# A change to a kernel

A Trainium2 kernel in raw Bass. Each change is traced through the code before it is run; then its result is given, and at the end why.

## The inputs

From the reference program:

~~~python
kernel_name = 'mk_cond_seq_d4_seqx_r4_4664d1'
~~~

The reference program's inputs, by name, type and shape:

~~~text
x: float32 [16, 256, 256]
condB_dt: float32 [16]
itok_B_0_15: int32 [16]
condB_t: float32 [16]
itok_B_34_63: int32 [16]
fside_Bx16xSxS_0: float32 [16, 16, 256, 256]
mask_Bx1xSxS_bk0: bool [16, 1, 256, 256]
L0_cond_A_grid: float32 [2, 256, 256]
L0_cond_B_grid: float32 [3, 256, 256]
L1_cond_down_W: float32 [64, 256]
L1_cond_down_b: float32 [64]
L1_cond_up_W: float32 [256, 64]
L1_cond_up_b: float32 [256]
L1_cond_expert_W: float32 [16, 64, 64]
L1_cond_expert_b: float32 [16, 64]
L1_cond_domain_emb: float32 [16, 64]
L1_cond_ln_gamma: float32 [256]
L1_cond_ln_beta: float32 [256]
L2_cond_W1: float32 [128, 512]
L2_cond_b1: float32 [512]
L2_cond_W2: float32 [512, 512]
L2_cond_b2: float32 [512]
L2_cond_Wsc: float32 [512, 256]
L2_cond_bsc: float32 [256]
L2_cond_Wsh: float32 [512, 256]
L2_cond_bsh: float32 [256]
L2_cond_gamma: float32 [256, 256]
L2_cond_beta: float32 [256, 256]
L2_cond_W_in: float32 [256, 256]
L2_cond_b_in: float32 [256]
L2_cond_W_out: float32 [256, 256]
L2_cond_b_out: float32 [256]
L3_cond_W_ada: float32 [256, 512]
L3_cond_b_ada: float32 [512]
L3_cond_Wq: float32 [256, 256]
L3_cond_bq: float32 [256]
L3_cond_Wk: float32 [256, 256]
L3_cond_bk: float32 [256]
L3_cond_Wv: float32 [256, 256]
L3_cond_bv: float32 [256]
L3_cond_Wo: float32 [256, 256]
L3_cond_bo: float32 [256]
L3_cond_W1: float32 [256, 1024]
L3_cond_b1: float32 [1024]
L3_cond_W2: float32 [1024, 256]
L3_cond_b2: float32 [256]
L3_cond_g2: float32 [256]
L3_cond_beta2: float32 [256]
~~~

## The kernel

This version passes the check below. Parts that the changes do not touch are left out, as marked.

~~~python
from contextlib import ExitStack
import numpy as np
import concourse.bass as bass
from concourse import mybir
ALU = mybir.AluOpType
ACT = mybir.ActivationFunctionType
AXX = mybir.AxisListType.X
F32 = mybir.dt.float32
BF16 = mybir.dt.bfloat16
I32 = mybir.dt.int32
U8 = mybir.dt.uint8
P = 128
B, S, D = 16, 256, 256
PAIRS = B // 2
H, DH = 16, 16
A, E = 64, 16
EROW = 32
FF = 1024
FB = FF // P
C4 = 512
NC = 10
EPS = 1e-5
NEG = -1.0e30
BIG = 3.0e38
PAIR_W = 3 * DH
BATCH = 4
TILE = 32
CH = 2
NCH = 2 * H // CH
RING = 4
LEAD = 1
HEADS = 2 * H
Q_PART = [2, 1, 0, 1, 0, 0]
K_PART = [0, 1, 2, 0, 1, 0]
Q_PLACE = [2 - part for part in Q_PART]
STACK_RUNS = [(0, 3), (3, 2), (5, 1)]
STACK = len(Q_PART) * DH
MAGIC = 12582912.0
# ... lines 39 to 41 left out
(C_SCALE, C_SHIFT, C_ONESC, C_SHIFT3, C_DT, C_EB) = (0, 2, 4, 6, 8, 9)
LINKS = {"front": 60, "back": 4, "pool": 8, "pool_back": 2}
LOOP = (2, PAIRS - 1)
LAG_T, LAG_V = 2, 3
SLOTS = HEADS
AT = {"ctx_spread": (21, 38), "ctx": (20, 36), "ctx_scale": (20, 36), "wo": (21, 37), "x5": (22, 38),
# ... lines 48 to 59 left out
SP_AT = {"front": (0, 7), "small": (2, 10), "stacks": (2, 10), "mask": 6}
END = 2 * SLOTS
STEPS = FB // 2
GROUP = 8
GROUPS = HEADS // GROUP
BATCHES = HEADS // BATCH
ORDER = [0, 2, 4, 6, 1, 3, 5, 7]
PR = 2
SIG = 1.702
def wait_alone(eng, sem, value):
    eng.wait_ge(sem, value)
    eng.nop(nofuse=True)
def window(ap, offset, dims):
    first = list(ap.ap[0])
    return bass.AP(ap.tensor, ap.offset + offset, [first] + [list(d) for d in dims])
def adapter_to_attention_kernel(nc, i, out):
    with ExitStack() as keep:
        def sb(name, shape, dt=F32):
            return keep.enter_context(nc.sbuf_tensor(name, shape, dt))
        def sem(name):
            return keep.enter_context(nc.semaphore(name))
        ident = sb("ident", [P, P])
        identb = sb("identb", [P, P], BF16)
        mean_mat = sb("mean_mat", [P, P])
        half_neg = sb("half_neg", [P, 4])
        gradT = sb("gradT", [P, 2, S])
        lapT = sb("lapT", [P, 2, S])
        gA0, gB0, gB1, gB2, gU, gW = (sb(n, [P, 2, D]) for n in ("gA0", "gB0", "gB1", "gB2h", "gU", "gW"))
        edge1 = sb("edge1", [P, 2, 8])
        edge3 = sb("edge3", [P, 2, 8])
        downT = sb("downT", [P, 2, A])
        down_b = sb("down_b", [A, 1])
        upT = sb("upT", [A, D])
        gammaT = sb("gammaT", [P, 2, S])
        betaT = sb("betaT", [P, 2, S])
        w_in = sb("w_in", [P, 2, D])
        w_out = sb("w_out", [P, 2, D])
        wq, wk, wv, wo = (sb(n, [P, 2, D]) for n in ("wq", "wk", "wv", "wo"))
        w1 = sb("w1", [P, 2, FF])
        w2 = sb("w2", [P, FB, D])
        b_in, bq, bk, g2, beta2 = (sb(n, [P, 2]) for n in ("b_in", "bq", "bk", "g2", "beta2"))
        b1 = sb("b1", [P, FB])
        b1s = sb("b1s", [P, FB])
        up_b, ln_g, ln_b, b_out, bv, bo, b2 = (
            sb(n, [P, D]) for n in ("up_b", "ln_g", "ln_b", "b_out", "bv", "bo", "b2"))
        cond = sb("cond", [P, B, NC])
        sel_dram = nc.dram_tensor("sel_dram", [B, A, A], F32, kind="Internal").ap()
        part_dram = nc.dram_tensor("part_dram", [2, 2, 3, D, S], BF16, kind="Internal").ap()
        w_loaded = sem("w_loaded")
        scaled = sem("scaled")
        ones_set = sem("ones_set")
        WEIGHT_LOADS = [
            (gradT, "gradT"), (lapT, "lapT"), (downT, "downT"), (w_in, "L2_cond_W_in"),
            (w_out, "L2_cond_W_out"), (wq, "L3_cond_Wq"), (wk, "L3_cond_Wk"), (wv, "L3_cond_Wv"),
            (wo, "L3_cond_Wo"), (w1, "L3_cond_W1"), (w2, "L3_cond_W2"), (gammaT, "gammaT"),
            (betaT, "betaT"),
        ]
        COLUMN_LOADS = [(b_in, "L2_cond_b_in"), (bk, "L3_cond_bk"), (g2, "L3_cond_g2"),
                        (beta2, "L3_cond_beta2"), (b1, "L3_cond_b1")]
        ROW_LOADS = [(up_b, "L1_cond_up_b"), (ln_g, "L1_cond_ln_gamma"), (ln_b, "L1_cond_ln_beta"),
                     (b_out, "L2_cond_b_out"), (bv, "L3_cond_bv"), (bo, "L3_cond_bo"),
                     (b2, "L3_cond_b2")]
        N_LOADS = len(WEIGHT_LOADS) + len(COLUMN_LOADS) + len(ROW_LOADS) + 3
        setup(nc, i, locals())
        F = sb("F", [P, 4, D])
        bufs = sb("front", [P, 2, 9, 2, D])
        p_a0, p_b0, p_b1, p_b2, p_u, p_w, X1, X3, x1 = ([bufs[:, b, n] for b in range(2)] for n in range(9))
        x1T = p_a0
        hidT = [t[0:A, 0, :] for t in p_b0]
        expT = [t[0:A, 1, :] for t in p_b0]
        res1 = p_b1
        xs = p_b2
        x2 = p_u
        x2T = p_a0
        yT = p_w
        zT = X1
        x2b = X3
        x3 = x1
        xn3 = p_b1
        qkf = [p_a0, p_b0]
        rest = [p_b2, p_u]
        part_room = [bufs[:, b, 5:8].rearrange("p n t s -> p (n t s)").bitcast(BF16) for b in range(2)]
        parts = [[part_room[b][:, w * 6 * D:(w + 1) * 6 * D].rearrange("p (j n) -> p j n", j=3) for b in range(2)]
                 for w in range(2)]
        ew = sb("ew", [A, 2, A])
        cp = sb("cp", [P, 2, NC])
        qs = sb("q_stack", [P, H * 2 * S], BF16)
        ks = sb("k_stack", [P, H * 2 * S], BF16)
        stacks = [t[0:STACK, :].rearrange("p (h n) -> p h n", h=H) for t in (qs, ks)]
        ffT = sb("ffT", [P, FB, S])
        x4T = sb("x4T", [P, 2, 2 * S])
        V = sb("V", [P, 4, H // 2, PAIR_W])
        bias = sb("bias", [P, RING, CH * 2, S])
        mask_raw = sb("mask_raw", [P, 4, S], U8)
        mask_add = sb("mask_add", [P, 4, S], BF16)
        nmax = sb("nmax", [P, HEADS, 2])
        Pr = sb("Pr", [P, PR, 2, S])
        PT = sb("PT", [P, BATCH, 2, S])
# ... lines 158 to 177 left out
        G, SP_, TP = (keep.enter_context(nc.psum_tensor(n, [P, 2, 512], F32))
                      for n in ("G", "scores_ps", "PT_ps"))
        CP, FP = (keep.enter_context(nc.psum_tensor(n, [P, 512], F32)) for n in ("ctx_ps", "ff_ps"))
        Gt = G[:, :, :].rearrange("p c (t n) -> p (c t) n", t=2)
        GF = [G[:, b, :].rearrange("p (c s) -> p c s", c=2) for b in range(2)]
        Ft = FP[:, :].rearrange("p (t n) -> p t n", t=2)
        f_loaded, cond_loaded, ew_loaded = (
            [sem(f"{n}{b}") for b in range(2)] for n in ("f_loaded", "cond_loaded", "ew_loaded"))
# ... lines 186 to 190 left out
        down_mm, hid_ok, exp_mm, expT_ok, up_mm, res1_ok = (
            sem(n) for n in ("down_mm", "hid_ok", "exp_mm", "expT_ok", "up_mm", "res1_ok"))
# ... lines 193 to 215 left out
        sel_in = sel_dram.rearrange("(i b) a o -> i a b o", b=2)
# ... lines 217 to 219 left out
        def bc(ap, n):
            return window(ap, 0, [[0, n], list(ap.ap[1])])
        block = keep.enter_context(nc.Block())
        def run(eng, begin, head, front, back):
            def turn(j, first=False, second=False, last=False):
                begin(j)
                for n in range(SLOTS):
                    head(j, n, not first)
                    if not first and not second:
                        back(j - 2, n + 2 * SLOTS)
                    if not first:
                        back(j - 1, n + SLOTS)
                    back(j, n)
                    front(j, n + SLOTS)
                    if not last:
                        front(j + 1, n)
            begin(-1)
            for n in range(SLOTS):
                front(0, n)
            turn(0, first=True)
            turn(1, second=True)
            with eng.Fori(LOOP[0], LOOP[1]) as j:
                turn(j)
            turn(PAIRS - 1, last=True)
            begin(PAIRS)
            for n in range(END):
                head(PAIRS - 1, n + HEADS, True)
                back(PAIRS - 2, n + 2 * SLOTS)
                back(PAIRS - 1, n + SLOTS)
        def seqs(step, n):
            return [b for b in range(2) if AT[step][b] == n]
        def pieces(step, n):
            return [(b, m) for b in range(2) for m in range(len(AT[step][b])) if AT[step][b][m] == n]
        def later(j):
            return not isinstance(j, int) or j > 0
        def head_at(n):
            b, slot = divmod(n, H)
            return b, slot // GROUP * GROUP + ORDER[slot % GROUP]
        def lagged(j, n, lag, with_back):
            if n >= lag:
                return (j, n - lag) if n - lag < HEADS else None
            return (j - 1, n - lag + HEADS) if with_back else None
        class Links:
            def __init__(self, eng, name):
                self.eng, self.name = eng, name
                self.before, self.n, self.loop = 0, 0, False
            def begin(self, j):
                if self.loop:
                    assert self.n == LINKS[self.name], (self.name, self.n)
                self.before += self.n * (LOOP[1] - LOOP[0] if self.loop else 1)
                self.n, self.loop, self.base = 0, not isinstance(j, int), self.before
                if self.loop:
                    self.base = j * LINKS[self.name] + (self.before - LOOP[0] * LINKS[self.name])
            def __call__(self, ins, alone=False):
                self.n += 1
                ins.then_inc(done[self.name], 1)
                value = self.base + self.n
                if alone:
                    wait_alone(self.eng, done[self.name], value)
                else:
                    self.eng.wait_ge(done[self.name], value)
        @block.sync
        def _(sp):
            def load_front(j, b):
                sp.dma_start(F[:, 2 * b:2 * b + 2, :], x_in[j, :, 2 * b:2 * b + 2, :]).then_inc(f_loaded[b], 16)
            def load_small(j, b):
                sp.dma_start(cp[:, b, :], cond_in[:, j, b, :]).then_inc(cond_loaded[b], 16)
                sp.dma_start(ew[:, b, :], sel_in[j, :, b, :]).then_inc(ew_loaded[b], 16)
            def load_mask(j):
                sp.dma_start(mask_raw[:, :, :], mask_in[j]).then_inc(mask_loaded, 16)
            def load_stacks(j, b):
                wait_alone(sp, part_written[b], (j + 1) * 32)
                for w, order in enumerate((Q_PLACE, K_PART)):
                    for s, count in STACK_RUNS:
                        src = part_in[w, b, order[s] * DH:(order[s] + count) * DH]
                        sp.dma_start(stacks[w][s * DH:(s + count) * DH, :, b * S:(b + 1) * S], src
                                     ).then_inc(stack_loaded[b], 16)
            def turn(j, first, last):
                for c in range(NCH):
                    for b in range(2):
                        if c == SP_AT["front"][b] and not last:
                            wait_alone(sp, x1_pre, LEAD + 2 * j + b + 1)
                            load_front(j + 1, b)
                        if c == SP_AT["small"][b] and not last:
                            wait_alone(sp, x4T_ok, LEAD + 2 * j + b + 1)
                            load_small(j + 1, b)
                        if c == SP_AT["stacks"][b]:
                            if not first:
                                wait_alone(sp, score_mm, (j - 1) * HEADS + (b + 1) * H)
                            load_stacks(j, b)
                    if c == SP_AT["mask"] and not last:
                        wait_alone(sp, mask_ok, 2 * (j + 1))
                        load_mask(j + 1)
                    if not first or c >= RING:
                        wait_alone(sp, prob_ok, LEAD + j * HEADS + CH * (c - RING + 1))
                    for n in range(CH):
                        b, h = head_at(CH * c + n)
                        sp.dma_start(bias[:, c % RING, 2 * n:2 * n + 2, :],
                                     side_in[j, :, 2 * (b * H + h):2 * (b * H + h) + 2, :]
                                     ).then_inc(bias_loaded[c % RING], 16)
            for b in range(2):
                load_front(0, b)
                load_small(0, b)
            load_mask(0)
            turn(0, True, False)
            with sp.Fori(1, PAIRS - 1) as j:
                turn(j, False, False)
            turn(PAIRS - 1, False, True)
        @block.gpsimd
        def _(pool):
            link_f, link_b = Links(pool, "pool"), Links(pool, "pool_back")
            def begin(j):
                link_f.begin(j)
                link_b.begin(j)
            def next_mask(j, b):
                pool.wait_ge(mask_loaded, (j + 1) * 16)
                if later(j):
                    pool.wait_ge(score_mm, (j - 1) * HEADS + (b + 1) * H)
                pool.nop(nofuse=True)
                half = slice(2 * b, 2 * b + 2)
                nc.gpsimd.tensor_scalar(mask_add[:, half, :], mask_raw[:, half, :], NEG, None, ALU.mult).then_inc(mask_ok, 1)
            def inv_std(link, v, r, v_ok, r_ok, count):
                wait_alone(pool, v_ok, count)
                link(nc.gpsimd.tensor_scalar(r, v, EPS, None, ALU.add))
                nc.gpsimd.tensor_tensor(r, r, half_neg[:, 0:r.shape[1]], ALU.pow).then_inc(r_ok, 1)
            def front(j, n):
                def inv(b, m, k):
                    inv_std(link_f, var[:, b, 0:m], rstd[:, b, 0:m], var_ok[b], rstd_ok[b], 4 * j + k + 1)
                for b in seqs("prods_p", n):
                    pool.wait_ge(f_loaded[b], (j + 1) * 16)
                    if later(j):
                        pool.wait_ge(part_written[b], j * 32)
                    for dst, grid in ((p_a0, gA0), (p_b1, gB1)):
                        nc.gpsimd.tensor_tensor(dst[b], F[:, 2 * b:2 * b + 2, :], grid[:, :, :],
                                                ALU.mult).then_inc(prods, 1)
                for b in seqs("res1", n):
                    pool.wait_ge(x1_ok, 2 * j + b + 1)
                    nc.gpsimd.tensor_tensor(res1[b], x1[b], bc(up_b[:, :], 2), ALU.add).then_inc(res1_ok, 1)
                for b in seqs("inv0", n):
                    inv(b, 2, 0)
                for b in seqs("inv1", n):
                    inv(b, 1, 1)
                for b in seqs("x2b", n):
                    pool.wait_ge(x2_ok, 2 * j + b + 1)
                    nc.gpsimd.tensor_tensor(x2b[b], x2[b], bc(b_out[:, :], 2), ALU.add).then_inc(x2b_ok, 1)
                for b in seqs("inv2", n):
                    inv(b, 1, 2)
                for b in seqs("inv3", n):
                    inv(b, 2, 3)
            def back(j, n):
# ... lines 370 to 379 left out
                for b in seqs("x5b", n):
                    pool.wait_ge(hn_ok, 2 * j + b + 1)
                    half = slice(2 * b, 2 * b + 2)
                    nc.gpsimd.tensor_tensor(x5b[:, half, :], x5[:, half, :], bc(b2[:, :], 2), ALU.add).then_inc(x5b_ok, 1)
            def head(j, n, with_back):
                last = isinstance(j, int) and j == PAIRS - 1
                if n == AT["mask"][0] and not last and n < SLOTS:
                    next_mask(j + 1, 0)
                if n == AT["mask"][1] and with_back:
                    next_mask(j, 1)
# ... lines 390 to 395 left out
        def _(dve):
            link, link_b = Links(dve, "front"), Links(dve, "back")
            def begin(j):
                link.begin(j)
                link_b.begin(j)
            def row_stats(link, src, st, m, v, v_ok):
                tiles = src.shape[1]
                for t in range(tiles):
                    ins = nc.vector.bn_stats(out=st[:, t, :], in_=src[:, t, :])
                link(ins, alone=True)
                for t in range(tiles):
                    ins = nc.vector.bn_aggr(out=m[:, t, :], in_=st[:, t, :])
                link(ins)
                nc.vector.tensor_copy(v, m[:, :, 1]).then_inc(v_ok, 1)
            def row_norm(dst, src, m, r):
                for t in range(src.shape[1]):
                    ins = nc.vector.tensor_scalar(dst[:, t, :], src[:, t, :], m[:, t, 0:1], r[:, t:t + 1],
                                                  ALU.subtract, ALU.mult)
                return ins
            def whole_stats(link, b, x):
                for c in range(2):
                    ins = nc.vector.bn_stats(out=stats[:, 2 * b + c, :], in_=x[:, c, :])
                link(ins, alone=True)
                link(nc.vector.bn_aggr(out=mv[:, 2 * b, :],
                                       in_=stats[:, 2 * b:2 * b + 2, :].rearrange("p c n -> p (c n)")))
                mean, square = ms[:, b, 0:1], ms[:, b, 1:2]
                nc.vector.tensor_copy(mean, mv[:, 2 * b, 0:1])
                link(nc.vector.tensor_tensor(square, mv[:, 2 * b, 0:1], mv[:, 2 * b, 0:1], ALU.mult))
                nc.vector.tensor_tensor(square, square, mv[:, 2 * b, 1:2], ALU.add).then_inc(mstat_ok[b], 1)
            def whole_var(link, b, count):
                dve.wait_ge(mstat_mm[b], count)
                nc.vector.tensor_copy(gs[:, b, :], G[:, b, 0:2]).then_inc(mstat_read[b], 1)
                dve.wait_ge(mstat_read[b], count)
                link(nc.vector.tensor_tensor(nmr[:, b:b + 1], gs[:, b, 0:1], gs[:, b, 0:1], ALU.mult))
                nc.vector.tensor_tensor(var[:, b, 0:1], gs[:, b, 1:2], nmr[:, b:b + 1], ALU.subtract).then_inc(var_ok[b], 1)
            def affine(link, dst, src, b):
                link(nc.vector.scalar_tensor_tensor(out=dst, in0=src, scalar=gs[:, b, 0:1], in1=gammaT[:, :, :],
                                                    op0=ALU.subtract, op1=ALU.mult))
                nc.vector.scalar_tensor_tensor(out=dst, in0=dst, scalar=rstd[:, b, 0:1], in1=betaT[:, :, :],
                                               op0=ALU.mult, op1=ALU.add).then_inc(affine_ok[b], 1)
# ... lines 436 to 532 left out
            def back(j, n):
# ... lines 534 to 537 left out
                for b in seqs("x5", n):
                    half = slice(2 * b, 2 * b + 2)
                    dve.wait_ge(wo_mm, LEAD + 2 * j + b + 1)
                    if later(j):
                        dve.wait_ge(stored[b], 16 * j)
                    nc.vector.tensor_tensor(x5[:, half, :], Ft, bc(bo[:, :], 2), ALU.add).then_inc(x5_ok, 1)
                    dve.wait_ge(x5_ok, 2 * j + b + 1)
                    row_stats(link_b, x5[:, half, :], back_stats[:, half, :], back_mv[:, half, :],
                              back_var[:, half, 0], back_var_ok)
                for b in seqs("hn", n):
                    half = slice(2 * b, 2 * b + 2)
                    dve.wait_ge(back_rstd_ok, 2 * j + b + 1)
                    row_norm(hn, x5[:, half, :], back_mv[:, half, :], back_rstd[:, half, 0]).then_inc(hn_ok, 1)
                for b, m in pieces("ff", n):
                    dve.wait_ge(tanh_ok, (2 * j + b) * STEPS + m + 1)
# ... lines 553 to 555 left out
                for b in seqs("out", n):
                    dve.wait_ge(w2_mm, 2 * j + b + 1)
                    dve.wait_ge(x5b_ok, 2 * j + b + 1)
                    half = x5b[:, 2 * b:2 * b + 2, :]
                    nc.vector.tensor_tensor(half, Ft, half, ALU.add).then_inc(out_ok, 1)
            def bias_and_max(j, n):
                c = n // CH
                dve.wait_ge(bias_loaded[c % RING], (j * (NCH // RING) + c // RING + 1) * 16 * CH)
                dve.wait_ge(score_mm, j * HEADS + n + 1)
                dve.nop(nofuse=True)
                for q in range(2):
                    t = bias[:, c % RING, 2 * (n % CH) + q, :]
                    nc.vector.tensor_tensor_reduce(
                        out=t, in0=SP_[:, n % 2, q * S:(q + 1) * S],
                        in1=t, scale=-1.0, scalar=BIG,
                        op0=ALU.add, op1=ALU.min, accum_out=nmax[:, n, q:q + 1]).then_inc(biased, 1)
            def finish_ctx(j, g):
                b, half = divmod(g, 2)
                dve.wait_ge(pv_mm, LEAD + j * BATCHES + 2 * (g + 1))
                if half == 0 and later(j):
                    dve.wait_ge(spread_ok, 2 * (j - 1) + b + 1)
                nc.vector.reciprocal(rinv[:, g, :, :], rsum[:, g, :, :])
                nc.vector.tensor_copy(ctxU[:, half, b * S:(b + 1) * S], CP[:, 0:S]).then_inc(ctx_ok, 1)
            def head(j, n, with_back):
                if n % GROUP == LAG_V and (n > LAG_V or with_back) and n <= HEADS + LAG_V:
                    if n > LAG_V:
                        finish_ctx(j, n // GROUP - 1)
                    else:
                        finish_ctx(j - 1, GROUPS - 1)
                if n < HEADS:
                    bias_and_max(j, n)
# ... lines 587 to 591 left out
        def _(act):
            def evac(dst, src, done_sem, scale=1.0, b=0.0):
                ins = nc.scalar.activation(dst, src, ACT.Identity, bias=b, scale=scale)
                if done_sem is not None:
                    ins.then_inc(done_sem, 1)
            def front(j, n):
                for b in seqs("relu", n):
                    act.wait_ge(x1_pre, LEAD + 2 * j + b + 1)
                    nc.scalar.activation(x1[b], x1[b], ACT.Relu).then_inc(x1_ok, 1)
                for b in seqs("x1T", n):
                    act.wait_ge(x1_tr, 2 * j + b + 1)
                    evac(x1T[b], GF[b], x1T_ok)
                for b in seqs("hid", n):
                    act.wait_ge(down_mm, 2 * j + b + 1)
                    nc.scalar.activation(hidT[b], GF[b][0:A, 0, :], ACT.Gelu, bias=down_b[:, 0:1]).then_inc(hid_ok, 1)
                for b in seqs("expT", n):
                    act.wait_ge(exp_mm, 2 * j + b + 1)
                    evac(expT[b], GF[b][0:A, 1, :], expT_ok, b=cp[0:A, b, C_EB:C_EB + 1])
                for k in range(2):
                    for b in seqs(("y0", "y1")[k], n):
                        act.wait_ge(affine_ok[b], 2 * j + k + 1)
                        src = (x2T, zT)[k][b]
                        for c in range(2):
                            ins = nc.scalar.activation(yT[b][:, c, :], src[:, c, :], ACT.Silu,
                                                       bias=cp[:, b, C_SHIFT + c:C_SHIFT + c + 1],
                                                       scale=cp[:, b, C_SCALE + c:C_SCALE + c + 1])
                        ins.then_inc(y_ok[b], 1)
                for b in seqs("x4T", n):
                    act.wait_ge(x3_tr, 2 * j + b + 1)
                    if later(j):
                        act.wait_ge(wo_mm, LEAD + 2 * (j - 1) + b + 1)
                    for c in range(2):
                        evac(x4T[:, c, b * S:(b + 1) * S], GF[b][:, c, :], x4T_ok if c else None,
                             scale=cp[:, b, C_ONESC + c:C_ONESC + c + 1], b=cp[:, b, C_SHIFT3 + c:C_SHIFT3 + c + 1])
                for w in range(2):
                    for b in seqs(("qf", "kf")[w], n):
                        act.wait_ge(qkv_mm[w], 2 * j + b + 1)
                        for c in range(2):
                            evac(qkf[w][b][:, c, :], GF[b][:, c, :], qk_ok[w] if c else None,
                                 scale=(DH ** -0.5, 1.0)[w], b=(bq, bk)[w][:, c:c + 1])
                for w in range(2):
                    for b in seqs(("q_out", "k_out")[w], n):
                        act.wait_ge(split_ok[w], 2 * j + b + 1)
                        act.dma_start(part_out[w, b], parts[w][b].rearrange("p j (c n) -> p j c n", c=2)
                                      ).then_inc(part_written[b], 16)
# ... lines 637 to 657 left out
            def head(j, n, with_back):
                if n < HEADS:
                    g, h = n // GROUP, ORDER[n % GROUP]
                    if with_back or n >= PR:
                        act.wait_ge(pt_tr, LEAD + j * HEADS + n - PR + 1)
                    for q in range(2):
                        act.wait_ge(biased, LEAD + j * 2 * HEADS + 2 * n + q + 1)
                        ins = nc.scalar.activation(Pr[:, n % PR, q, :], bias[:, n // CH % RING, 2 * (n % CH) + q, :],
                                                   ACT.Exp, bias=nmax[:, n, q:q + 1], scale=-1.0,
                                                   accum_out=rsum[:, g, q, h:h + 1])
                    ins.then_inc(prob_ok, 1)
                copy_pt(lagged(j, n, LAG_T, with_back))
            def copy_pt(which):
                if which is None:
                    return
                j, m = which
                act.wait_ge(pt_tr, LEAD + j * HEADS + m + 1)
                if m % BATCH == 0:
                    act.wait_ge(pv_mm, LEAD + j * BATCHES + m // BATCH)
                nc.scalar.activation(PT[:, m % BATCH, :, :].rearrange("p c q -> p (c q)"),
                                     TP[:, m % 2, :], ACT.Identity).then_inc(pt_ok, 1)
# ... lines 679 to 682 left out
            for b in range(2):
                act.wait_ge(stored[b], 16 * PAIRS)
        @block.tensor
        def _(pe):
            def turned(dst, src):
                for t in range(2):
                    for c in range(2):
                        ins = pe.transpose(dst[:, c, t * P:(t + 1) * P], src[:, t, c * P:(c + 1) * P], ident[:, :])
                return ins
            def by_feature(w, xT, b):
                for m in range(2):
                    for c in range(2):
                        ins = pe.matmul(GF[b][:, m, :], w[:, c, m * P:(m + 1) * P], xT[:, c, :],
                                        start=(c == 0), stop=(c == 1))
                return ins
            def by_token(w, xT, b):
                for t in range(2):
                    for c in range(2):
                        ins = pe.matmul(GF[b][:, t, :], xT[:, c, t * P:(t + 1) * P], w[:, c, :],
                                        start=(c == 0), stop=(c == 1))
                return ins
            def front(j, n):
                for b in seqs("l0", n):
                    pe.wait_ge(l0_in, 2 * j + b + 1)
                    if later(j):
                        pe.wait_ge(V_ok, 2 * (j - 1) + b + 1)
                    for m in range(2):
                        for s, (mat, x) in enumerate(((gradT, X1), (lapT, p_b0))):
                            for c in range(2):
                                ins = pe.matmul(GF[b][:, m, :], mat[:, c, m * P:(m + 1) * P], x[b][:, c, :],
                                                start=(s == 0 and c == 0), stop=(s == 1 and c == 1))
                    ins.then_inc(l0_mm, 1)
                for b in seqs("x1_turn", n):
                    pe.wait_ge(x1_ok, 2 * j + b + 1)
                    turned(GF[b], x1[b]).then_inc(x1_tr, 1)
                for b in seqs("down", n):
                    pe.wait_ge(x1T_ok, 2 * j + b + 1)
                    for c in range(2):
                        ins = pe.matmul(GF[b][0:A, 0, :], downT[:, c, :], x1T[b][:, c, :],
                                        start=(c == 0), stop=(c == 1))
                    ins.then_inc(down_mm, 1)
                for b in seqs("expert", n):
                    pe.wait_ge(hid_ok, 2 * j + b + 1)
                    wait_alone(pe, ew_loaded[b], (j + 1) * 16)
                    pe.matmul(GF[b][0:A, 1, :], ew[:, b, :], hidT[b], start=True, stop=True).then_inc(exp_mm, 1)
                for b in seqs("up", n):
                    pe.wait_ge(expT_ok, 2 * j + b + 1)
                    for t in range(2):
                        ins = pe.matmul(GF[b][:, t, :], expT[b][:, t * P:(t + 1) * P], upT[:, :], start=True, stop=True)
                    ins.then_inc(up_mm, 1)
                for k in range(2):
                    for b in seqs(("avg0", "avg1")[k], n):
                        pe.wait_ge(mstat_ok[b], 2 * j + k + 1)
                        pe.matmul(G[:, b, 0:2], mean_mat[:, :], ms[:, b, :], start=True, stop=True).then_inc(mstat_mm[b], 1)
                    if k == 0:
                        for b in seqs("x2_turn", n):
                            pe.wait_ge(mstat_read[b], 2 * j + 1)
                            turned(GF[b], x2[b]).then_inc(x2_tr, 1)
                        for b in seqs("w_in", n):
                            pe.wait_ge(y_ok[b], 2 * j + 1)
                            by_feature(w_in, yT[b], b).then_inc(win_mm, 1)
                for b in seqs("w_out", n):
                    pe.wait_ge(mstat_read[b], 2 * j + 2)
                    pe.wait_ge(y_ok[b], 2 * j + 2)
                    by_token(w_out, yT[b], b).then_inc(wout_mm, 1)
                for b in seqs("x3_turn", n):
                    pe.wait_ge(xn3_ok, 2 * j + b + 1)
                    turned(GF[b], xn3[b]).then_inc(x3_tr, 1)
                for b in seqs("q", n):
                    pe.wait_ge(x4T_ok, LEAD + 2 * j + b + 1)
                    by_feature(wq, x4T[:, :, b * S:(b + 1) * S], b).then_inc(qkv_mm[0], 1)
                for b in seqs("k", n):
                    pe.wait_ge(qk_ok[0], 2 * j + b + 1)
                    by_feature(wk, x4T[:, :, b * S:(b + 1) * S], b).then_inc(qkv_mm[1], 1)
                for b in seqs("v", n):
                    pe.wait_ge(qk_ok[1], 2 * j + b + 1)
                    by_token(wv, x4T[:, :, b * S:(b + 1) * S], b).then_inc(qkv_mm[2], 1)
# ... lines 760 to 801 left out
            def scores(j, h):
                b, hh = head_at(h)
                pe.wait_ge(biased, LEAD + j * 2 * HEADS + 2 * max(h - 1, 0))
                pe.matmul(SP_[:, h % 2, :], identb[:, :], mask_add[:, 2 * b:2 * b + 2, :].rearrange("p q k -> p (q k)"),
                          start=True, stop=False)
                for q in range(2):
                    ins = pe.matmul(SP_[:, h % 2, q * S:(q + 1) * S],
                                    stacks[0][:, hh, b * S + q * P:b * S + (q + 1) * P],
                                    stacks[1][:, hh, b * S:(b + 1) * S], start=False, stop=(q == 1))
                ins.then_inc(score_mm, 1)
            def turn_p(which):
                if which is None:
                    return
                j, m = which
                pe.wait_ge(prob_ok, LEAD + j * HEADS + m + 1)
                pe.wait_ge(pt_ok, LEAD + j * HEADS + max(m - 1, 0))
                for q in range(2):
                    for c in range(2):
                        ins = pe.transpose(TP[:, m % 2, c * S + q * P:c * S + (q + 1) * P],
                                           Pr[:, m % PR, q, c * P:(c + 1) * P], ident[:, :])
                ins.then_inc(pt_tr, 1)
            def times_v(which):
# ... lines 824 to 831 left out
                if not odd:
                    pe.wait_ge(ctx_ok, LEAD + j * GROUPS + 2 * b + half)
                if part == 0:
                    pe.wait_ge(V_ok, 2 * j + b + 1)
# ... lines 836 to 842 left out
            def head(j, n, with_back):
                if n in (0, H):
                    pe.wait_ge(mask_ok, 2 * j + n // H + 1)
                    pe.wait_ge(stack_loaded[n // H], (j + 1) * 16 * 2 * len(STACK_RUNS))
                if n < HEADS:
                    scores(j, n)
                times_v(lagged(j, n, LAG_V, with_back))
                turn_p(lagged(j, n, LAG_T, with_back))
            for s in (pv_mm, pt_tr, wo_mm):
                pe.sem_inc(s, LEAD)
            pe.wait_ge(w_loaded, N_LOADS * 16)
            pe.wait_ge(scaled, 3)
            pe.wait_ge(identb_ok, 1)
            run(pe, lambda j: None, head, front, back)
def setup(nc, i, k):
    with ExitStack() as ctx:
        def sb(name, shape, dt=F32):
            return ctx.enter_context(nc.sbuf_tensor(name, shape, dt))
        def sem(name):
            return ctx.enter_context(nc.semaphore(name))
        ident, mean_mat, half_neg, cond, sel_dram = (k[n] for n in ("ident", "mean_mat", "half_neg", "cond", "sel_dram"))
        w_loaded = k["w_loaded"]
# ... lines 865 to 879 left out
        idf, idc, one_c, one_v, ok = (sb(n, [EROW + 1, B]) for n in ("idf", "idc", "one_c", "one_v", "ok"))
        etab = sb("etab", [EROW + 1, A * A])
        ebt = sb("ebt", [EROW + 1, A])
        demb = sb("demb", [E, A])
# ... lines 884 to 889 left out
        ps = [ctx.enter_context(nc.psum_tensor(f"setup_ps{n}", [P, 512], F32)) for n in range(8)]
        tab_zero, c_loaded, small, id_ok, enc_ok, sin_ok, se_ok = (
            sem(n) for n in ("tab_zero", "c_loaded", "small", "id_ok", "enc_ok", "sin_ok", "se_ok"))
        h1_mm, h1_ok, h2_mm, h2_ok, cond_mm, sel_mm, sel_ok, sel_stored, chain, idn, acts = (
            sem(n) for n in ("h1_mm", "h1_ok", "h2_mm", "h2_ok", "cond_mm", "sel_mm", "sel_ok", "sel_stored", "chain", "idn", "acts"))
        cond_zero, a_loaded = sem("cond_zero"), sem("a_loaded")
        block = ctx.enter_context(nc.Block())
        def cols(name):
            return i[name]
        def mat(name):
            return i[name].rearrange("(c p) n -> p c n", p=P)
        A_LOADS = [(rown[:, :], i["row_number"]), (idi[:, :], i["itok_B_0_15"].partition_broadcast(EROW + 1)),
                   (demb[:, :], i["L1_cond_domain_emb"])]
        N_A = len(A_LOADS) + 3
        C_LOADS = [
# ... lines 905 to 919 left out
        N_C = len(C_LOADS)
        @block.sync
        def _(sp):
            for dst, src in A_LOADS:
                sp.dma_start(dst, src).then_inc(a_loaded, 16)
            sp.wait_ge(tab_zero, 2)
            sp.dma_start(etab[0:E, :], i["expertT"]).then_inc(a_loaded, 16)
            sp.dma_start(etab[EROW:EROW + 1, :], i["eye64"]).then_inc(a_loaded, 16)
            sp.dma_start(ebt[0:E, :], i["L1_cond_expert_b"]).then_inc(a_loaded, 16)
            for dst, src in C_LOADS:
                sp.dma_start(dst, src).then_inc(c_loaded, 16)
            sp.wait_ge(sel_ok, 8)
            sp.dma_start(sel_dram.rearrange("b a o -> b (a o)"), sel[:, :]).then_inc(sel_stored, 16)
            sp.wait_ge(sel_stored, 16)
        @block.gpsimd
        def _(pool):
            nc.gpsimd.memset(etab[:, :], 0.0).then_inc(tab_zero, 1)
            nc.gpsimd.memset(ebt[:, :], 0.0).then_inc(tab_zero, 1)
            nc.gpsimd.memset(cond[:, :, :], 0.0).then_inc(cond_zero, 1)
            nc.gpsimd.memset(half_neg[:, :], -0.5).then_inc(tab_zero, 1)
            nc.gpsimd.memset(mean_mat[:, :], 1.0 / P)
            nc.gpsimd.memset(ident[:, :], 0.0).then_inc(idn, 1)
            pool.wait_ge(idn, 1)
            nc.gpsimd.affine_select(out=ident[:, :], in_=ident[:, :], compare_op=ALU.not_equal, fill=1.0,
                                    base=0, pattern=[[-1, P]], channel_multiplier=1).then_inc(idn, 1)
        @block.scalar
        def _(act):
            for dst, name in k["WEIGHT_LOADS"]:
                act.dma_start(dst[:, :, :], mat(name)).then_inc(w_loaded, 16)
            for dst, name in k["COLUMN_LOADS"] + [(k["bq"], "L3_cond_bq")]:
                act.dma_start(dst[:, :], cols(name)).then_inc(w_loaded, 16)
            act.dma_start(k["upT"][:, :], i["upT"]).then_inc(w_loaded, 16)
            for dst, name in k["ROW_LOADS"]:
                act.dma_start(dst[:, :], i[name].partition_broadcast(P)).then_inc(w_loaded, 16)
            act.dma_start(k["down_b"][:, :], i["L1_cond_down_b"].rearrange("(a o) -> a o", o=1)).then_inc(w_loaded, 16)
            act.wait_ge(enc_ok, 1)
            nc.scalar.activation(sn[:, :, :], red[:, :, :], ACT.Sin).then_inc(sin_ok, 1)
            act.wait_ge(sin_ok, 1)
            nc.scalar.activation(se[:, :, :], sn[:, 1:3, :], ACT.Silu).then_inc(se_ok, 1)
            act.wait_ge(h1_mm, 1)
            for m in range(4):
                nc.scalar.activation(h1[:, m, :], ps[0][:, m * B:(m + 1) * B], ACT.Silu,
                                     bias=cb1[:, m:m + 1]).then_inc(h1_ok, 1)
            act.wait_ge(w_loaded, k["N_LOADS"] * 16)
            nc.scalar.mul(k["bq"][:, :], k["bq"][:, :], DH ** -0.5).then_inc(k["scaled"], 1)
            nc.scalar.mul(k["b1s"][:, :], k["b1"][:, :], SIG / 2).then_inc(k["scaled"], 1)
            nc.scalar.mul(k["w2"][:, :, :], k["w2"][:, :, :], 0.5).then_inc(k["scaled"], 1)
            act.wait_ge(k["scaled"], 3)
        @block.vector
        def _(dve):
            n = [0]
            def link(ins):
                n[0] += 1
                ins.then_inc(chain, 1)
                dve.wait_ge(chain, n[0])
# ... lines 975 to 982 left out
            for c in range(8):
                dve.wait_ge(sel_mm, c + 1)
                nc.vector.tensor_copy(sel[:, c * 512:(c + 1) * 512], ps[4 + c % 4][0:B, :]).then_inc(sel_ok, 1)
            dve.wait_ge(c_loaded, N_C * 16)
            link(nc.vector.tensor_copy(t3[:, :], t3i[:, :]))
# ... lines 988 to 1025 left out
            for m in range(4):
                nc.vector.tensor_scalar(h2[:, m, :], ps[1][:, m * B:(m + 1) * B], cb2[:, m:m + 1], None,
                                        ALU.add).then_inc(h2_ok, 1)
            dve.wait_ge(cond_mm, 1)
            for m in range(8):
                one = 1.0 if C_ONESC <= m < C_SHIFT3 else 0.0
                nc.vector.tensor_scalar(cond[:, :, m], ps[2][:, m * B:(m + 1) * B], cb[:, m:m + 1], one,
                                        ALU.add, ALU.add)
            nc.vector.tensor_copy(cond[:, :, C_DT], dt_row[:, :])
            nc.vector.tensor_copy(cond[0:A, :, C_EB], ps[3][0:A, 0:B])
        @block.tensor
        def _(pe):
            pe.wait_ge(a_loaded, N_A * 16)
            pe.wait_ge(id_ok, 1)
            for c in range(8):
                if c >= 4:
                    pe.wait_ge(sel_ok, c - 3)
                pe.matmul(ps[4 + c % 4][0:B, :], one_v[:, :], etab[:, c * 512:(c + 1) * 512],
                          start=True, stop=True).then_inc(sel_mm, 1)
            pe.wait_ge(c_loaded, N_C * 16)
            pe.wait_ge(sin_ok, 1)
            for m in range(4):
                ins = pe.matmul(ps[0][:, m * B:(m + 1) * B], cW1[:, m * P:(m + 1) * P], sn[:, 0, :],
                                start=True, stop=True)
            ins.then_inc(h1_mm, 1)
            pe.wait_ge(h1_ok, 4)
            for m in range(4):
                for c in range(4):
                    ins = pe.matmul(ps[1][:, m * B:(m + 1) * B], cW2[:, c, m * P:(m + 1) * P], h1[:, c, :],
                                    start=(c == 0), stop=(c == 3))
            ins.then_inc(h2_mm, 1)
            pe.wait_ge(h2_ok, 4)
            pe.wait_ge(se_ok, 1)
            for m in range(8):
                w, x, kk, col = ((cWsc, h2, 4, m), (cWsh, h2, 4, m - 2), (cWada, se, 2, m - 4))[
                    0 if m < 2 else 1 if m < 4 else 2]
                for c in range(kk):
                    ins = pe.matmul(ps[2][:, m * B:(m + 1) * B], w[:, c, col * P:(col + 1) * P], x[:, c, :],
                                    start=(c == 0), stop=(c == kk - 1))
            pe.matmul(ps[3][0:A, 0:B], ebt[:, :], one_v[:, :], start=True, stop=False)
            pe.matmul(ps[3][0:A, 0:B], demb[:, :], one_c[0:E, :], start=False, stop=True).then_inc(cond_mm, 1)
_DIRECT = ['x', 'condB_dt', 'itok_B_0_15', 'condB_t', 'itok_B_34_63', 'fside_Bx16xSxS_0', 'mask_Bx1xSxS_bk0',
           'L0_cond_A_grid', 'L0_cond_B_grid', 'L1_cond_down_b', 'L1_cond_up_b', 'L1_cond_expert_b',
           'L1_cond_domain_emb', 'L1_cond_ln_gamma', 'L1_cond_ln_beta', 'L2_cond_W1', 'L2_cond_b1',
           'L2_cond_W2', 'L2_cond_b2', 'L2_cond_Wsc', 'L2_cond_bsc', 'L2_cond_Wsh', 'L2_cond_bsh',
           'L2_cond_W_in', 'L2_cond_b_in', 'L2_cond_W_out', 'L2_cond_b_out', 'L3_cond_W_ada', 'L3_cond_b_ada',
           'L3_cond_Wq', 'L3_cond_bq', 'L3_cond_Wk', 'L3_cond_bk', 'L3_cond_Wv', 'L3_cond_bv', 'L3_cond_Wo',
           'L3_cond_bo', 'L3_cond_W1', 'L3_cond_b1', 'L3_cond_W2', 'L3_cond_b2', 'L3_cond_g2', 'L3_cond_beta2']
_COLUMNS = ['L2_cond_b1', 'L2_cond_b2', 'L2_cond_bsc', 'L2_cond_bsh', 'L3_cond_b_ada', 'L2_cond_b_in', 'L3_cond_bq',
            'L3_cond_bk', 'L3_cond_g2', 'L3_cond_beta2', 'L3_cond_b1']
def _shape_constants():
# ... lines 1077 to 1082 left out
    cols = np.zeros((P, 4), np.float32)
    def freqs(half):
        step = np.float32(-np.log(10000.0) / (half - 1))
        return np.exp(np.arange(half, dtype=np.float32) * step).astype(np.float32)
    cols[:, 0] = np.tile(freqs(P // 2), 2)
# ... lines 1088 to 1095 left out
def kernel(**inputs):
# ... lines 1097 to 1114 left out
    for name, a in data.items():
        arrays[f"in_{name}_dram"] = a
        aps[name] = nc.dram_tensor(f"in_{name}_dram", a.shape, _mybir.dt.from_np(a.dtype), kind="ExternalInput").ap()
    out = nc.dram_tensor("out_0_dram", (B, S, D), _mybir.dt.float32, kind="ExternalOutput").ap()
# ... lines 1119 to 1122 left out
~~~

## The check

Each version is built for the chip and then run in the instruction-level simulator with its race detector on. The run must end, and the outputs must be finite and agree with the reference within bounds. A version can fail by a data race, a semaphore race, a deadlock, NaN or inf, wrong values, a read of memory that it has not written, or a refusal by the build. The simulator fills memory that was never written with NaN and refuses most reads of bytes that still belong to an earlier tile.

## Change 1, to the kernel above

~~~diff
--- before.py
+++ after.py
@@ -88,8 +88,8 @@
         edge1 = sb("edge1", [P, 2, 8])
         edge3 = sb("edge3", [P, 2, 8])
         downT = sb("downT", [P, 2, A])
-        down_b = sb("down_b", [A, 1])
-        upT = sb("upT", [A, D])
+        down_b = sb("down_b", [P, 1])
+        upT = sb("upT", [P, D])
         gammaT = sb("gammaT", [P, 2, S])
         betaT = sb("betaT", [P, 2, S])
         w_in = sb("w_in", [P, 2, D])
@@ -119,14 +119,14 @@
         ROW_LOADS = [(up_b, "L1_cond_up_b"), (ln_g, "L1_cond_ln_gamma"), (ln_b, "L1_cond_ln_beta"),
                      (b_out, "L2_cond_b_out"), (bv, "L3_cond_bv"), (bo, "L3_cond_bo"),
                      (b2, "L3_cond_b2")]
-        N_LOADS = len(WEIGHT_LOADS) + len(COLUMN_LOADS) + len(ROW_LOADS) + 3
+        N_LOADS = len(WEIGHT_LOADS) + len(COLUMN_LOADS) + len(ROW_LOADS) + 5
         setup(nc, i, locals())
         F = sb("F", [P, 4, D])
         bufs = sb("front", [P, 2, 9, 2, D])
         p_a0, p_b0, p_b1, p_b2, p_u, p_w, X1, X3, x1 = ([bufs[:, b, n] for b in range(2)] for n in range(9))
         x1T = p_a0
-        hidT = [t[0:A, 0, :] for t in p_b0]
-        expT = [t[0:A, 1, :] for t in p_b0]
+        hidT = [t[:, 0, 0:P] for t in p_b0]
+        expT = [t[:, 1, 0:P] for t in p_b0]
         res1 = p_b1
         xs = p_b2
         x2 = p_u
@@ -141,7 +141,7 @@
         part_room = [bufs[:, b, 5:8].rearrange("p n t s -> p (n t s)").bitcast(BF16) for b in range(2)]
         parts = [[part_room[b][:, w * 6 * D:(w + 1) * 6 * D].rearrange("p (j n) -> p j n", j=3) for b in range(2)]
                  for w in range(2)]
-        ew = sb("ew", [A, 2, A])
+        ew = sb("ew", [P, 2, A])
         cp = sb("cp", [P, 2, NC])
         qs = sb("q_stack", [P, H * 2 * S], BF16)
         ks = sb("k_stack", [P, H * 2 * S], BF16)
@@ -284,7 +284,8 @@
                 sp.dma_start(F[:, 2 * b:2 * b + 2, :], x_in[j, :, 2 * b:2 * b + 2, :]).then_inc(f_loaded[b], 16)
             def load_small(j, b):
                 sp.dma_start(cp[:, b, :], cond_in[:, j, b, :]).then_inc(cond_loaded[b], 16)
-                sp.dma_start(ew[:, b, :], sel_in[j, :, b, :]).then_inc(ew_loaded[b], 16)
+                for t in range(2):
+                    sp.dma_start(ew[t * A:(t + 1) * A, b, :], sel_in[j, :, b, :]).then_inc(ew_loaded[b], 16)
             def load_mask(j):
                 sp.dma_start(mask_raw[:, :, :], mask_in[j]).then_inc(mask_loaded, 16)
             def load_stacks(j, b):
@@ -603,10 +604,10 @@
                     evac(x1T[b], GF[b], x1T_ok)
                 for b in seqs("hid", n):
                     act.wait_ge(down_mm, 2 * j + b + 1)
-                    nc.scalar.activation(hidT[b], GF[b][0:A, 0, :], ACT.Gelu, bias=down_b[:, 0:1]).then_inc(hid_ok, 1)
+                    nc.scalar.activation(hidT[b], GF[b][:, 0, 0:P], ACT.Gelu, bias=down_b[:, 0:1]).then_inc(hid_ok, 1)
                 for b in seqs("expT", n):
                     act.wait_ge(exp_mm, 2 * j + b + 1)
-                    evac(expT[b], GF[b][0:A, 1, :], expT_ok, b=cp[0:A, b, C_EB:C_EB + 1])
+                    evac(expT[b], GF[b][:, 1, 0:P], expT_ok, b=cp[:, b, C_EB:C_EB + 1])
                 for k in range(2):
                     for b in seqs(("y0", "y1")[k], n):
                         act.wait_ge(affine_ok[b], 2 * j + k + 1)
@@ -718,17 +719,22 @@
                 for b in seqs("down", n):
                     pe.wait_ge(x1T_ok, 2 * j + b + 1)
                     for c in range(2):
-                        ins = pe.matmul(GF[b][0:A, 0, :], downT[:, c, :], x1T[b][:, c, :],
-                                        start=(c == 0), stop=(c == 1))
+                        for t in range(2):
+                            ins = pe.matmul(GF[b][t * A:(t + 1) * A, 0, 0:P], downT[:, c, :],
+                                            x1T[b][:, c, t * P:(t + 1) * P], start=(c == 0), stop=(c == 1))
                     ins.then_inc(down_mm, 1)
                 for b in seqs("expert", n):
                     pe.wait_ge(hid_ok, 2 * j + b + 1)
-                    wait_alone(pe, ew_loaded[b], (j + 1) * 16)
-                    pe.matmul(GF[b][0:A, 1, :], ew[:, b, :], hidT[b], start=True, stop=True).then_inc(exp_mm, 1)
+                    wait_alone(pe, ew_loaded[b], (j + 1) * 32)
+                    for t in range(2):
+                        rows = slice(t * A, (t + 1) * A)
+                        ins = pe.matmul(GF[b][rows, 1, 0:P], ew[rows, b, :], hidT[b][rows, :], start=True, stop=True)
+                    ins.then_inc(exp_mm, 1)
                 for b in seqs("up", n):
                     pe.wait_ge(expT_ok, 2 * j + b + 1)
                     for t in range(2):
-                        ins = pe.matmul(GF[b][:, t, :], expT[b][:, t * P:(t + 1) * P], upT[:, :], start=True, stop=True)
+                        ins = pe.matmul(GF[b][:, t, :], expT[b][t * A:(t + 1) * A, :], upT[t * A:(t + 1) * A, :],
+                                        start=True, stop=True)
                     ins.then_inc(up_mm, 1)
                 for k in range(2):
                     for b in seqs(("avg0", "avg1")[k], n):
@@ -948,10 +954,12 @@
                 act.dma_start(dst[:, :, :], mat(name)).then_inc(w_loaded, 16)
             for dst, name in k["COLUMN_LOADS"] + [(k["bq"], "L3_cond_bq")]:
                 act.dma_start(dst[:, :], cols(name)).then_inc(w_loaded, 16)
-            act.dma_start(k["upT"][:, :], i["upT"]).then_inc(w_loaded, 16)
+            for t in range(2):
+                act.dma_start(k["upT"][t * A:(t + 1) * A, :], i["upT"]).then_inc(w_loaded, 16)
             for dst, name in k["ROW_LOADS"]:
                 act.dma_start(dst[:, :], i[name].partition_broadcast(P)).then_inc(w_loaded, 16)
-            act.dma_start(k["down_b"][:, :], i["L1_cond_down_b"].rearrange("(a o) -> a o", o=1)).then_inc(w_loaded, 16)
+            for t in range(2):
+                act.dma_start(k["down_b"][t * A:(t + 1) * A, :], i["L1_cond_down_b"].rearrange("(a o) -> a o", o=1)).then_inc(w_loaded, 16)
             act.wait_ge(enc_ok, 1)
             nc.scalar.activation(sn[:, :, :], red[:, :, :], ACT.Sin).then_inc(sin_ok, 1)
             act.wait_ge(sin_ok, 1)
@@ -1032,7 +1040,7 @@
                 nc.vector.tensor_scalar(cond[:, :, m], ps[2][:, m * B:(m + 1) * B], cb[:, m:m + 1], one,
                                         ALU.add, ALU.add)
             nc.vector.tensor_copy(cond[:, :, C_DT], dt_row[:, :])
-            nc.vector.tensor_copy(cond[0:A, :, C_EB], ps[3][0:A, 0:B])
+            nc.vector.tensor_copy(cond[:, :, C_EB], ps[3][:, 0:B])
         @block.tensor
         def _(pe):
             pe.wait_ge(a_loaded, N_A * 16)
@@ -1062,8 +1070,11 @@
                 for c in range(kk):
                     ins = pe.matmul(ps[2][:, m * B:(m + 1) * B], w[:, c, col * P:(col + 1) * P], x[:, c, :],
                                     start=(c == 0), stop=(c == kk - 1))
-            pe.matmul(ps[3][0:A, 0:B], ebt[:, :], one_v[:, :], start=True, stop=False)
-            pe.matmul(ps[3][0:A, 0:B], demb[:, :], one_c[0:E, :], start=False, stop=True).then_inc(cond_mm, 1)
+            for t in range(2):
+                half = ps[3][t * A:(t + 1) * A, 0:B]
+                pe.matmul(half, ebt[:, :], one_v[:, :], start=True, stop=False)
+                ins = pe.matmul(half, demb[:, :], one_c[0:E, :], start=False, stop=True)
+            ins.then_inc(cond_mm, 1)
 _DIRECT = ['x', 'condB_dt', 'itok_B_0_15', 'condB_t', 'itok_B_34_63', 'fside_Bx16xSxS_0', 'mask_Bx1xSxS_bk0',
            'L0_cond_A_grid', 'L0_cond_B_grid', 'L1_cond_down_b', 'L1_cond_up_b', 'L1_cond_expert_b',
            'L1_cond_domain_emb', 'L1_cond_ln_gamma', 'L1_cond_ln_beta', 'L2_cond_W1', 'L2_cond_b1',
~~~

### Trace

1. The diff, hunk by hunk.
 - `down_b` and `upT` grow from 64 to 128 partitions.
 - `N_LOADS` goes from +3 to +5.
 - `hidT` and `expT` become `[128, 128]` views of `p_b0`, at tile rows 0 and 1.
 - `ew` becomes `[P, 2, A]`, loaded by two DMAs on `ew_loaded[b]`.
 - The Gelu and `expT` activations read 128 partitions by 128 columns of `GF[b]`.
 - `down`, `expert` and `up` matmuls are split over `t` by partition halves; `ew_loaded` is awaited at `(j + 1) * 32`.
 - `upT` and `down_b` each get two loads.
 - In setup, `cond[:, :, C_EB]` takes all 128 partitions of `ps[3]`, which two matmul pairs now fill.

2. Space: does SBUF grow? Bytes per partition are unchanged: `down_b` 4, `upT` 256 × 4, `ew` 2 × 64 × 4. Only the partition count rises, so nothing is added along the free dimension.

3. Load count: the list lengths cover three lists. Beyond them stand `bq`, two `upT` loads and two `down_b` loads: 1 + 2 + 2 = 5. Every increment is 16, so `N_LOADS * 16` is the complete total, and `pe.wait_ge(w_loaded, N_LOADS * 16)` covers both halves of `upT`. The printed `act.wait_ge(w_loaded, k["N_LOADS"] * 16)` in setup covers `down_b` before Gelu.

4. `ew_loaded[b]`: each `load_small(j, b)` issues two DMAs, +32. For j = 0 the wait is 32, for j = 3 it is 128, for j = 7 it is 256. Could an increment of the next trip meet an earlier wait? `load_small(j + 1, b)` stands behind `wait_alone(sp, x4T_ok, LEAD + 2 * j + b + 1)`, and x4T of pair j is computed after the expert stage of j through `up_mm` and its successors. Thus all 32(j + 1) are met only by loads already issued, and the old `ew` is consumed before it is overwritten. Any further waits on this semaphore would be in omitted lines.

5. `cond`: does the bias row reach partitions 64 to 127? For t = 0 and t = 1 `half = ps[3][t * A:(t + 1) * A, 0:B]` takes the `ebt` and `demb` products, [64, 16] each. `ins.then_inc(cond_mm, 1)` is on the last matmul, and matmuls complete in program order, so DVE's `dve.wait_ge(cond_mm, 1)` covers both. The start flags of t = 1 clear quadrants 2 and 3 only; t = 0 lies in quadrants 0 and 1. Both pairs use operands beginning at partition 0, so the row start does not change between the halves. `cond[:, :, C_EB]` is [128, 16], as is `ps[3][:, 0:B]`.

6. `down`: order is c0t0 (start), c0t1 (start), c1t0, c1t1. Does the second start destroy the first partial sum? The Trainium skill's PSUM page gives the zero region as the bank times the written quadrants. t = 0 writes partitions 0–63, t = 1 writes 64–127, hence two independent groups. K is 128 in all four, so there are no separate row tiles. Output start partition 64 with M = 64 is a legal column position. Columns 0:128 of `GF[b]` hold tokens t·128 to t·128 + 127 on half t.

7. `hidT` overwrites partitions 64–127 of `p_b0[b]`, formerly left alone here. The printed readers of `p_b0` before it are the `l0` matmuls, which precede `x1_pre`, `x1_ok`, x1T and `down`. The later writer is `qkf[1]`, after `up`. `hidT` sits at row 0 and `expT` at row 1, so they do not overlap. Other aliases, if any, are in lines 158–177, left out.

8. `expert`: `ew[rows, b, :]` is [64, 64] and `hidT[b][rows, :]` is [64, 128], both starting at partition 0 or 64. Output lands on partitions 0–63 or 64–127 of columns 256:384. So t = 0 is row tile 0, column tile 0; t = 1 is row tile 64, column tile 64. Both target the bank of `G[:, b, :]`, but in disjoint quadrants. The skill's measured collisions are per bank and quadrant, while the quoted guide is stricter about row tiles sharing a bank. This pair is therefore doubtful rather than decided.

9. `up`: t = 0 uses `expT[b][0:64, :]` and `upT[0:64, :]`; t = 1 uses `expT[b][64:128, :]` and `upT[64:128, :]`. K = 64, so the row tiles start at 0 and at 64. The output is `GF[b][:, t, :]`: 128 partitions, columns 0:256 for t = 0 and 256:512 for t = 1.
 `G` is `[P, 2, 512]` F32, so `G[:, b, :]` is 512 × 4 = 2048 bytes, exactly one bank. Both matmuls write the same bank in all four quadrants.

10. What orders those two writes? The only wait is `pe.wait_ge(expT_ok, 2 * j + b + 1)`, before both; between them nothing, and only the last carries `then_inc(up_mm, 1)`. Does queue order suffice? The TensorE page says matmuls on different row groups of the array run concurrently, starting about 4 ns apart. The PSUM page says two TensorE writes from different row tiles of one tiling mode into one bank and quadrant raise a collision, measured at 4 or more fp32 columns; here there are 256. In-order completion does not remove the overlap. Before the change both operands started at partition 0, the same row tile, so the hazard did not exist.

11. Might disjoint columns save it? Collisions are judged by bank and quadrant, not address, so columns 0:256 against 256:512 do not help. The pattern occurs at the first pair, j = 0, b = 0, and at every later one.

12. Arithmetic otherwise: token t·128 + p uses expT half t, all 64 features and the full `upT` copy, so `GF[b][:, t, :]` would hold the right sums. The duplicated `C_EB` and `down_b` give the right bias on both halves, and no unwritten byte is read in the printed lines.

13. Weighing: loads, semaphore counts, aliases and values hold in what is printed. The fault is the pair of `up` matmuls from row tiles 0 and 64 into one bank with nothing between them; the diagonal `expert` pair, issued earlier, is a weaker candidate of the same kind. The forecast is a PSUM bank conflict. The remaining doubt is whether the check observes conflicts between two instructions of one engine.

Verdict before the run: it fails with a data race (chance of passing: 30 in 100).

### Result

The version failed with a data race.

~~~text
PsumBankConflict: PSUM bank conflict (core 0): PE WRITE(G) and the earlier PE WRITE(G) both use PSUM bank 0, partitions 0-31, and nothing orders them: the earlier instruction is PE instruction #75 and engine PE is only synchronized with PE instructions through #74. PSUM collision: two Tensor Engine matmuls from different row tiles (stationary operands at SBUF partitions 0 and 64, tiling mode 64x128) write the same PSUM bank quadrant (partitions 0-127 and 0-127) without ordering. The PE array runs different row tiles of one tiling mode concurrently; on trn2 this is NRT error 1004 (PSUM_COLLISION) at 4 or more fp32 columns per matmul and silently wrong sums at 1-2 columns.
Prior Instruction I-5180 :  PE Matmult wait:S[expT_ok]>=1 out=[dt.float32@G_set:[[1024, 128], [1, 256]]] in=[dt.float32@upT_set:[[256, 64], [1, 256]], dt.float32@front_set+768:[[9216, 64], [1, 128]]] start_tensor_calc=True stop_tensor_calc=True tile_size=(64, 128) tile_position=(0, 0) 
Current Instruction I-5181 :  PE Matmult out=[dt.float32@G_set+256:[[1024, 128], [1, 256]]] in=[dt.float32@upT_set+16384:[[256, 64], [1, 256]], dt.float32@front_set+590592:[[9216, 64], [1, 128]]] start_tensor_calc=True stop_tensor_calc=True tile_size=(64, 128) tile_position=(64, 0)  update:S[up_mm]++1
~~~

## Trying a fix

Steps 9 and 10 found this fault. I-5180 and I-5181 are the t = 0 and t = 1 `up` matmuls for b = 0, at tile positions (0, 0) and (64, 0), both in bank 0 of `G`. A completion wait between them is missing.

~~~diff
--- before.py
+++ after.py
@@ -191,4 +191,5 @@
         down_mm, hid_ok, exp_mm, expT_ok, up_mm, res1_ok = (
             sem(n) for n in ("down_mm", "hid_ok", "exp_mm", "expT_ok", "up_mm", "res1_ok"))
+        up_half = sem("up_half")
         x2_ok, x2_tr, win_mm, x2b_ok, wout_mm, xn3_ok, x3_tr, x4T_ok, V_ok = (
             sem(n) for n in ("x2_ok", "x2_tr", "win_mm", "x2b_ok", "wout_mm", "xn3_ok", "x3_tr", "x4T_ok", "V_ok"))
@@ -736,4 +737,7 @@
                         ins = pe.matmul(GF[b][:, t, :], expT[b][t * A:(t + 1) * A, :], upT[t * A:(t + 1) * A, :],
                                         start=True, stop=True)
+                        if t == 0:
+                            ins.then_inc(up_half, 1)
+                            pe.wait_ge(up_half, 2 * j + b + 1)
                     ins.then_inc(up_mm, 1)
                 for k in range(2):
~~~

The t = 0 matmul now completes before t = 1 starts, and `up_mm` keeps its count. `up_half` gains one per half, so 2 * j + b + 1 is exact if `up` alternates b as its neighbours do. It costs one semaphore, whose room is not printed. The diagonal `expert` pair writes disjoint quadrants and came before the report without one. Later faults in left-out lines remain the main risk. Chance of passing: 87 in 100.

The patched version passed the check.

The pass confirms that a completion wait between the two `up` matmuls satisfies the check; the patched version was not run on a chip. The patch cures the fault. It keeps the split and orders the two matmuls. "One per half" means one per `b`: only t = 0 increments `up_half`. The order of `b` was a guess at the left-out lines of `AT`. The `expert` pair remains unordered, in disjoint quadrants.

## Why change 1 failed

The rule is on the PSUM page of the Trainium skill: TensorE writes from different row tiles of one tiling mode into one bank and quadrant collide unless they are ordered. In-order issue and completion do not keep them apart. Before the change, both `up` operands started at partition 0, so a single row tile protected the shared bank. A chip would be harmed: the page gives error 1004 at 4 or more fp32 columns, and here there are 256.

The trace in hindsight. Steps 9 and 10 decided it and hold. The byte, column and semaphore figures recount correctly, and 13 + 5 + 7 + 5 loads make 30.

The result settles the doubt in step 13 about two instructions of one engine. The `expert` pair of step 8 had already run in the b = 0 trip, since `expT_ok` follows `exp_mm`, and the checker did not object to disjoint quadrants. The patched version keeps that pair with no wait between its matmuls and passes. The vendor's guide quoted on the PSUM page bars different row tiles from one bank at the same time without naming quadrants, so the pass does not show that this pair is safe on a chip.

Steps 4 and 7 lean on left-out lines for the order through `x4T_ok` and `x1_pre`.

To carry over. When a matmul's contraction is moved to another row tile, such as SBUF partitions 64 to 127 beside one at 0 to 63, check whether both matmuls run in one tiling mode and both outputs share a PSUM bank and quadrant; disjoint columns and issue order do not separate different row tiles of one tiling mode, but a wait on the first matmul's completion does.
